# A change to a kernel

A Trainium2 kernel in raw Bass. Each change is traced through the code before it is run; then its result is given, and at the end why.

## The inputs

From the reference program:

~~~python
kernel_name = 'mk_vit_tower_d2_tok_img768_r4_accd10'
~~~

The reference program's inputs, by name, type and shape:

~~~text
x: float32 [4, 3, 224, 224]
L0_tok_conv_w: float32 [192, 3, 4, 4]
L0_tok_conv_b: float32 [192]
L0_tok_k_w: float32 [96, 192]
L0_tok_k_b: float32 [96]
L0_tok_v_w: float32 [96, 192]
L0_tok_v_b: float32 [96]
L0_tok_q_w: float32 [96, 192]
L0_tok_q_b: float32 [96]
L0_tok_proj_w: float32 [192, 96]
L0_tok_proj_b: float32 [192]
L0_attn_Wq: float32 [192, 64]
L0_attn_Wk: float32 [192, 64]
L0_attn_Wv: float32 [192, 192]
L0_attn_Wf: float32 [192, 64]
L0_attn_bf: float32 [64]
L0_attn_Wo: float32 [192, 192]
L0_attn_gamma: float32 [192]
L0_attn_beta: float32 [192]
L0_ffn_w1: float32 [192, 96]
L0_ffn_b1: float32 [96]
L0_ffn_w2: float32 [96, 8]
L0_ffn_b2: float32 [8]
L0_ffn_down_w: float32 [8, 192, 256]
L0_ffn_down_b: float32 [8, 256]
L0_ffn_up_w: float32 [8, 256, 192]
L0_ffn_gamma: float32 [192]
L0_ffn_beta: float32 [192]
L1_attn_w_qkv: float32 [576, 192]
L1_attn_w_proj: float32 [192, 192]
L1_attn_b_proj: float32 [192]
L1_ffn_w_in: float32 [1024, 192]
L1_ffn_g_in: float32 [192]
L1_ffn_w_out: float32 [192, 512]
L1_ffn_g_out: float32 [512]
~~~

## The kernel

This version passes the check below. Parts that the changes do not touch are left out, as marked.

~~~python
from contextlib import ExitStack
import concourse.bass as bass
from concourse import mybir
F32 = mybir.dt.float32
F32R = mybir.dt.float32r
BF16 = mybir.dt.bfloat16
U32 = mybir.dt.uint32
I32 = mybir.dt.int32
ACT = mybir.ActivationFunctionType
ALU = mybir.AluOpType
AX = mybir.AxisListType
B = 4
TOK = 3136
D = 192
KC = 96
T = 112
TPI = TOK // T
NT = B * TPI
CH = 448
TPC = CH // T
# ... lines 21 to 35 left out
Y_SLOT = 7
REST_UNIT = 18
# ... lines 38 to 43 stand in the diff
def allocator(nc, ctx, held=None):
    def sb(name, shape, dt=F32):
        return ctx.enter_context(nc.sbuf_tensor(name, shape, dt))
    def ps(name, shape, dt=F32):
        return ctx.enter_context(nc.psum_tensor(name, shape, dt))
    def sem(name):
        s = ctx.enter_context(nc.semaphore(name))
        if held is not None:
            held.append(s)
        return s
    return sb, ps, sem
def mixer_phase(nc, ins, h, bns, eye, held):
    with ExitStack() as ctx:
        sb, ps, sem = allocator(nc, ctx, held)
# ... lines 58 to 87 left out
        w_in = sem("w_in")
# ... lines 89 to 99 left out
        y_out = sem("y_out")
# ... lines 101 to 111 left out
        dvec = sem("dvec")
        proj_rden = sem("proj_rden")
        stat_out = sem("stat_out")
# ... lines 115 to 146 left out
        def _(pool):
# ... lines 148 to 153 left out
            def split(b):
# ... lines 155 to 197 left out
        def _(pe):
# ... lines 199 to 232 left out
            def shift(g):
# ... lines 234 to 436 left out
def finish_stats(nc, name, bns, mean, rstd, vtok, eps, held=(), own=None):
    with ExitStack() as ctx:
        sb, ps, sem = allocator(nc, ctx, own)
# ... lines 440 to 457 left out
        def _(dve):
            nc.vector.tensor_tensor(mean[:], bns[:, :, 1], bns[:, :, 4], ALU.add).then_inc(done, 1)
            nc.vector.tensor_tensor(dif[:], bns[:, :, 1], bns[:, :, 4], ALU.subtract).then_inc(done, 1)
            nc.vector.tensor_tensor(var[:], bns[:, :, 2], bns[:, :, 5], ALU.add).then_inc(done, 1)
            dve.wait_ge(done, 3)
            nc.vector.tensor_scalar(mean[:], mean[:], 0.5, None, ALU.mult).then_inc(done, 1)
# ... lines 464 to 471 left out
            def link(ins):
                count[0] = count[0] + 1
                ins.then_inc(done, 1)
                dve.wait_ge(done, count[0])
# ... lines 476 to 482 stand in the diff
    VS = D + 2
    G3 = 3
    with ExitStack() as ctx:
        sb, ps, sem = allocator(nc, ctx, held)
# ... lines 487 to 490 left out
        wo = sb("wo", [KC, 2, D])
        betb = sb("betb", [KC, 2, T])
        brow = sb("brow2", [T, D])
        gam = sb("gam", [KC, 2])
# ... lines 495 to 516 left out
        bn = sb("bn2", [T, TPC, 6])
# ... lines 518 to 520 left out
        nT = sb("nT2", [KC, 2, CH])
        w1 = sb("w1_3", [KC, 2, KC])
        b1 = sb("b1_3", [KC, 1])
        w2 = sb("w2_3", [KC + 1, E])
        earlier = sb("before3", [T, T], F32R)
        all_rows = sb("ones3", [T, T], F32R)
        number = sb("number3", [T, E])
# ... lines 528 to 537 stand in the diff
        ex = sb("ex", [T, TPC, E])
        peak = sb("peak3", [T, TPC, 1])
        total = sb("total3", [T, TPC, 1])
        both = sb("both3", [T, TPC, 1])
        top = sb("top3", [T, TPC, E])
# ... lines 543 to 549 left out
        idx = [sb(f"idx3_{i}", [T, TPC * 2], U32) for i in range(G3)]
# ... lines 551 to 566 left out
        prt = pat[0:KC, 0:CH]
        plg = pat[:, CH:CH + TPC * E]
        prk = pat[:, 0:(TPC + 1) * E]
        names = ("w_in", "w_ready", "brow_mm", "minus_out", "xn_ready", "xtr_mm", "xn_half", "xH_out", "xL_out", "wx_in", "wx_high", "wx_low", "qk_mm", "ff_mm", "v_mm",
                 "v_out", "bias_out", "ntr_mm", "nT_out", "wo_mm", "h_out", "gate_in", "gate_out", "elu_in", "elu_out",
                 "cum_out", "dec_out", "qk_out", "ktr_mm", "ktok_out", "at_mm", "at_out", "st_mm", "snap_out",
                 "num_mm", "hhc", "hh_out", "agg_out", "rst_out", "h_half", "dvec", "poolc")
# ... lines 574 to 580 stand in the diff
        NR = 7
        def here(g):
            return 0 <= g < NC
        @block.sync
        def _(sp):
            sp.dma_start(wx[:], ins["wx"]).then_inc(S["wx_in"], 16)
            for dst, name in ((bff, "bff"), (gam, "gam2"),
                              (bet, "bet2"), (sgn, "sgn"), (mask, "mask")):
                sp.dma_start(dst[:], ins[name]).then_inc(S["w_in"], 16)
            sp.dma_start(wo[:], ins["wo2"]).then_inc(S["w_in"], 16)
            for dst, name in ((w1[:], "w1"), (b1[:], "b1"), (w2[:], "w2"), (before[:], "before"),
                              (number[:], "number"), (region[:], "region"), (steps[:], "steps")):
                sp.dma_start(dst, ins[name]).then_inc(R["w_in"], 16)
            for half in range(2):
                sp.dma_start(down[:, :, 2 + half, :].bitcast(F32), ins["down"][:, half]).then_inc(down_in[half], 16)
            sp.wait_ge(R["w_ready"], 2)
            for n in range(E - 1):
                r0 = E * REGION + n * CH
                sp.dma_start(rows_in[r0:r0 + CH].rearrange("(p q) d -> p (q d)", p=T), zero[:]).then_inc(
                    R["filled"], 16)
            sp.wait_ge(R["map_out"], 1)
            for e in range(E):
                r0 = sp.value_load(fill[0:1, e:e + 1], min_val=0, max_val=ROWS - CH)
                sp.dma_start(rows_in[bass.ds(r0, CH)].rearrange("(p q) d -> p (q d)", p=T), zero[:]).then_inc(
                    R["filled"], 16)
            sp.wait_ge(R["filled"], 16 * (2 * E - 1))
        @block.gpsimd
        def _(pool):
            for n, (buf, value) in enumerate(((ones[:], 1.0), (eps5[:], 1e-5), (mhalf[:], -0.5),
                                              (vt[:, :, D:V1], 1.0), (qt[M:128], 0.0), (kt[M:128], 0.0),
# ... lines 611 to 617 stand in the diff
                if g:
                    pool.wait_ge(S["rst_out"], g)
                pool.wait_ge(S["agg_out"], g + 1)
# ... lines 621 to 623 left out
            def factor_route(r):
                if r:
                    pool.wait_ge(R["rstd_out"], r)
                pool.wait_ge(R["agg_out"], r + 1)
                nc.gpsimd.tensor_tensor(veps3[:], agg3[:, :, 1], eps5[:], ALU.add).then_inc(R["veps_out"], 1)
# ... lines 629 to 649 stand in the diff
                    pool.wait_ge(R["high"], 2)
                    nc.gpsimd.memset(down[64:128, :, 3, :].bitcast(F32), 0.0).then_inc(R["cleared"], 1)
                    pool.wait_ge(R["cleared"], 1)
            pool.wait_ge(R["split"], 2)
            for i in range(G3):
                pool.wait_ge(scattered[i], 16 * 2 * TPC * len(range(i, NC, G3)))
        @block.tensor
        def _(pe):
            pe.wait_ge(S["w_in"], 16 * 6)
            pe.wait_ge(S["w_ready"], 8)
# ... lines 660 to 662 left out
            pe.wait_ge(S["w_ready"], 9)
# ... lines 664 to 666 left out
            pe.wait_ge(S["w_ready"], 10)
            def transpose_x(g):
# ... lines 669 to 675 left out
                mm.then_inc(S["xtr_mm"], 1)
            def project(g):
                pe.wait_ge(S["xL_out"], g + 1)
# ... lines 679 to 686 left out
            def values(g):
# ... lines 688 to 690 left out
                for q in range(TPC):
                    ts = slice(q * T, (q + 1) * T)
# ... lines 693 to 822 left out
        def _(act):
            nc.scalar.preload_act_table_set("natural_log_exp_and_others")
            act.wait_ge(S["minus_out"], 1)
            def normalise(g, tiles):
                if 0 in tiles and g >= 2:
                    act.wait_ge(S["xtr_mm"], g - 1)
                for q in tiles:
                    t = g * TPC + q
                    ac = nc.scalar.activation(xn[g % 2][:, q, 0:D], h[:, t, :], ACT.Identity, bias=minus[:, t:t + 1],
# ... lines 832 to 836 left out
            def normalise_route(r, tiles):
# ... lines 838 to 842 left out
                for q in tiles:
                    t = r * TPC + q
                    ac = nc.scalar.activation(x[:, q, 0:D], h[:, t, :], ACT.Identity, bias=minus[:, t:t + 1],
# ... lines 846 to 864 left out
            def gate(g):
# ... lines 866 to 891 left out
            def high(half):
# ... lines 893 to 946 left out
        def _(dve):
# ... lines 948 to 951 left out
            for c in range(2):
                ts = nc.vector.tensor_scalar(betb[:, c, :], ones[0:KC, 0:T], bet[:, c:c + 1], None, ALU.mult)
# ... lines 954 to 956 left out
            for c in range(2):
                ts = nc.vector.tensor_scalar(wo[:, c, :], wo[:, c, :], gam[:, c:c + 1], None, ALU.mult)
            ts.then_inc(S["w_ready"], 1)
            dve.wait_ge(S["brow_mm"], 2)
            for c in range(2):
                ts = nc.vector.scalar_tensor_tensor(wo[:, c, :], pqk[0:KC, 0:D], -1.0 / D, wo[:, c, :],
# ... lines 963 to 969 left out
            def sums_out(g):
                dve.wait_ge(S["num_mm"], g + 1)
                two = [pvo[:, i, 0:2 * VS].rearrange("p (q v) -> p q v", q=2) for i in range(2)]
                for i in range(2):
                    ts = nc.vector.tensor_scalar(den[:, 2 * i:2 * i + 2, :], two[i][:, :, D:V1], 1e-6, None, ALU.add)
# ... lines 975 to 978 left out
                for q in range(TPC):
                    ts = nc.vector.tensor_scalar(hh[:, q, :], two[q // 2][:, q % 2, 0:D], den[:, q, :], None, ALU.mult)
                ts.then_inc(S["hh_out"], 1)
            def sums_stats(g, tiles):
                dve.wait_ge(S["hh_out"], g + 1)
                for q in tiles:
                    bs = nc.vector.bn_stats(bn[:, q, :], hh[:, q, :])
# ... lines 986 to 992 left out
            def gate_in(g):
                dve.wait_ge(S["ff_mm"], g + 1)
                nc.vector.tensor_scalar(gates[:], pff[:, 0:CH], bff[:], ZMIN, ALU.add, ALU.max).then_inc(S["gate_in"], 1)
# ... lines 996 to 1003 left out
                nc.vector.tensor_copy(tail[:], cum[:, CH - 1:CH]).then_inc(S["dvec"], 1)
# ... lines 1005 to 1008 left out
                nc.vector.scalar_tensor_tensor(elu[:], pqk[:, 0:CH], 0.0, elu[:], ALU.max, ALU.add).then_inc(S["dvec"], 1)
# ... lines 1010 to 1031 left out
            def take_stats(g):
                dve.wait_ge(S["bias_out"], g + 1)
                for q in range(TPC):
                    bs = nc.vector.bn_stats(bns[:, g * TPC + q, :], h[:, g * TPC + q, :])
                bs.then_inc(R["stat_out"], 1)
                dve.wait_ge(R["stat_out"], g + 1)
                for q in range(TPC):
                    ag = nc.vector.bn_aggr(agg3[:, q, :], bns[:, g * TPC + q, :])
                ag.then_inc(R["agg_out"], 1)
            def offset(r):
                dve.wait_ge(R["rstd_out"], r + 1)
                ts = slice(r * TPC, (r + 1) * TPC)
# ... lines 1044 to 1046 left out
            def link(ins):
                links[0] = links[0] + 1
                ins.then_inc(R["dvec"], 1)
                dve.wait_ge(R["dvec"], links[0])
# ... lines 1051 to 1057 left out
            def largest(r):
                dve.wait_ge(R["ex_out"], r + 1)
                nc.vector.tensor_reduce(total[:, :, 0], ex[:], AX.X, ALU.add)
                for q in range(TPC):
                    mx = nc.vector.max(top[:, q, :], ex[:, q, :])
                link(mx)
                nc.vector.tensor_tensor(both[:], top[:, :, 0:1], top[:, :, 1:2], ALU.add)
            def choose(r):
                for q in range(TPC):
                    mx = nc.vector.max_index(which[:, q, :], top[:, q, :], ex[:, q, :])
                link(mx)
                link(nc.vector.tensor_tensor(pick[:], number[:].unsqueeze(1).unsqueeze(1).broadcast_to([T, TPC, 2, E]),
                                             which[:, :, 0:2].unsqueeze(3).broadcast_to([T, TPC, 2, E]), ALU.is_equal))
                nc.vector.tensor_tensor(sel[:], pick[:, :, 0, :], pick[:, :, 1, :], ALU.add).then_inc(R["sel_out"], 1)
# ... lines 1072 to 1079 stand in the diff
                                        run[:].unsqueeze(1).broadcast_to([T, TPC, E]), ALU.add).then_inc(R["pos_out"], 1)
                dve.wait_ge(R["pos_out"], r + 1)
                nc.vector.tensor_tensor(run[:], prk[:, TPC * E:(TPC + 1) * E], run[:], ALU.add).then_inc(R["rank_out"], 1)
            def places(r):
                link(nc.vector.tensor_tensor(spot[:], pick[:], pos[:].unsqueeze(2).broadcast_to([T, TPC, 2, E]), ALU.mult))
                link(nc.vector.tensor_reduce(row[:], spot[:].rearrange("p q k e -> p (q k) e"), AX.X, ALU.add))
                nc.vector.tensor_copy(idx[r % G3][:], row[:]).then_inc(R["idx_out"], 1)
                link(nc.vector.tensor_copy(slot[:, r * 2 * TPC:(r + 1) * 2 * TPC], row[:]))
            def split_low(half):
                rows = slice(0, 64 if half == 1 else 128)
                dve.wait_ge(R["high"], half + 1)
                lo = down[rows, :, 2 + half, :]
                nc.vector.tensor_tensor(lo, lo.bitcast(F32), down[rows, :, half, :].bitcast(F32),
                                        ALU.subtract).then_inc(R["split"], 1)
            def map_tiles():
                nc.vector.tensor_copy(fill[:], run[0:1]).then_inc(R["map_out"], 1)
# ... lines 1096 to 1107 left out
                nc.vector.tensor_scalar(tile_e[:], which_e[:], float(E - 1), None, ALU.min).then_inc(R["map_out"], 1)
                link(nc.vector.tensor_tensor(gone_t[:], steps[0:1], gone_t[:], ALU.subtract))
                link(nc.vector.tensor_scalar(which_e[:], which_e[:], float(REGION), None, ALU.mult))
                nc.vector.scalar_tensor_tensor(tile_r[:], gone_t[:], float(CH), which_e[:], ALU.mult,
                                               ALU.add).then_inc(R["map_out"], 1)
# ... lines 1113 to 1125 left out
            dve.wait_ge(R["w_in"], 16 * NR)
# ... lines 1127 to 1129 left out
            for g in range(NC + 3):
# ... lines 1131 to 1147 left out
                    sums_out(g)
                if here(g - 1):
# ... lines 1150 to 1155 stand in the diff
                    gate_in(g + 1)
                    elu_in(g + 1)
# ... lines 1158 to 1166 left out
                if here(g + 1):
                    q_and_k(g + 1)
# ... lines 1169 to 1182 stand in the diff
        with ExitStack() as inner:
            sbi, _, _ = allocator(nc, inner)
            tile_e = sbi("tile_e", [1, 64], I32)
# ... lines 1186 to 1203 stand in the diff
        z = [sb(f"z3_{m}", [128, CH]) for m in range(2)]
        zh = [[sb(f"zh{i}{m}", [128, CH], F32R) for m in range(2)] for i in range(2)]
        zl = [[sb(f"zl{i}{m}", [128, CH], F32R) for m in range(2)] for i in range(2)]
        yb = [sb(f"yb3_{i}", [T, TPC, D]) for i in range(2)]
        moved = sb("moved3", [T, NT * 2])
        jump = [sb(f"jump3_{i}", [T, NT * 2]) for i in range(2)]
# ... lines 1210 to 1216 stand in the diff
        wd_in = [sem(f"wd_in{i}_3b") for i in range(2)]
        up_in = [sem(f"up_in{i}_3b") for i in range(2)]
        block = ctx.enter_context(nc.Block())
        def tiles(eng, tile):
# ... lines 1221 to 1225 left out
            for t in (NTILE - 2, NTILE - 1):
                tile(t, t % 2, t // 2, last=(t == NTILE - 1), enter=False)
        def after(t, n):
            return not isinstance(t, int) or t >= n
        @block.sync
        def _(sp):
            sp.dma_start(downb[:], ins["downb"]).then_inc(S["w_in"], 16)
            def rows(ap, t):
                r0 = sp.value_load(tile_r[0:1, bass.ds(t, 1)], min_val=0, max_val=ROWS - CH)
                return ap[bass.ds(r0, CH)].rearrange("(p q) d -> p (q d)", p=T)
            def load(t, i):
                src = rows(rows_in, t)
# ... lines 1238 to 1243 stand in the diff
                src = down[:].bitcast(F32)[:, bass.ds(e, 1)].rearrange("p e w d -> p (e w d)")
                if after(t, 2):
                    sp.wait_ge(S["w_in"], 16)
                    sp.wait_ge(S["down_mm"], 2 * t - 2)
                sp.dma_start(wd[i][:].bitcast(F32).rearrange("p w d -> p (w d)"), src).then_inc(wd_in[i], 16)
            def tile(t, i, n, last=False, enter=True):
# ... lines 1250 to 1265 left out
        def _(pe):
            def expert(t):
                return pe.value_load(tile_e[0:1, bass.ds(t, 1)], min_val=0, max_val=E - 1)
            def front(t, i, n):
                pe.wait_ge(x_in[i], 16 * (n + 1))
                if not isinstance(t, int) or t > 0:
                    pe.wait_ge(S["xL_out"], t)
# ... lines 1273 to 1275 left out
                mm.then_inc(S["xtr_mm"], 1)
            def down_product(t, i, n):
                pe.wait_ge(wd_in[i], 16 * (n + 1))
                pe.wait_ge(S["xL_out"], t + 1)
                for m in range(2):
                    if not isinstance(t, int) or t > 0:
                        pe.wait_ge(S["z_out"], 2 * t - 1 + m)
# ... lines 1283 to 1314 left out
        def _(act):
# ... lines 1316 to 1322 left out
            def gelu(t, i):
                e = act.value_load(tile_e[0:1, bass.ds(t, 1)], min_val=0, max_val=E - 1)
                for m in range(2):
                    bias = downb[:, bass.ds(2 * e + m, 1)]
# ... lines 1327 to 1329 left out
                    act.wait_ge(S["down_mm"], 2 * t + m + 1)
                    nc.scalar.activation(z[m][:], pz[m][:, 0:CH], ACT.Gelu, bias=bias)
                    nc.scalar.activation(zh[i][m][:], pz[m][:, 0:CH], ACT.Gelu, bias=bias).then_inc(S["z_out"], 1)
            def store(t, i):
                act.wait_ge(S["w_in"], 16)
                act.wait_ge(S["y_out"], 2 * t + 2)
                act.dma_start(rows_out[bass.ds(t * CH, CH)].rearrange("(p q) d -> p (q d)", p=T),
                              yb[i][:].rearrange("p q d -> p (q d)")).then_inc(y_store[i], 16)
# ... lines 1338 to 1343 left out
            def high(half):
                act.wait_ge(up_in[half], 16)
                nc.scalar.copy(uph[:, half * E:(half + 1) * E, :],
                               upl[:, half * E:(half + 1) * E, :].bitcast(F32)).then_inc(S["high"], 1)
# ... lines 1348 to 1354 left out
        def _(pool):
            def tile(t, i, n, last=False, enter=True):
                for m in range(2):
                    if m or not isinstance(t, int) or t > 0:
                        pool.wait_ge(S["zl_out"], 2 * t + m)
                    pool.wait_ge(S["z_out"], 2 * t + m + 1)
                    nc.gpsimd.tensor_tensor(zl[i][m][:], z[m][:], zh[i][m][:].bitcast(F32),
                                            ALU.subtract).then_inc(S["zl_out"], 1)
            tiles(pool, tile)
        @block.vector
        def _(dve):
            def take_low(t, i):
                dve.wait_ge(S["xT_out"], t + 1)
# ... lines 1368 to 1380 stand in the diff
                    step[0] = step[0] + 1
                    ins.then_inc(S["dvec"], 1)
                    dve.wait_ge(S["dvec"], step[0])
                link(nc.vector.tensor_scalar(moved[:], slot[:], float(REGION), shift[:, 1:2], ALU.is_ge, ALU.mult))
                for e in range(2, E):
                    nc.vector.tensor_scalar(jump[e % 2][:], slot[:], float(e * REGION), shift[:, e:e + 1], ALU.is_ge,
                                            ALU.mult).then_inc(S["dvec"], 1)
                    step[0] = step[0] + 1
                    dve.wait_ge(S["dvec"], step[0])
                    link(nc.vector.tensor_tensor(moved[:], moved[:], jump[e % 2][:], ALU.add))
                nc.vector.tensor_tensor(place[:], slot[:], moved[:], ALU.add)
            def tile(t, i, n, last=False, enter=True):
                if not last:
# ... lines 1394 to 1399 stand in the diff
                dve.wait_ge(S["high"], half + 1)
                lo = upl[:, half * E:(half + 1) * E, :]
# ... lines 1402 to 1412 stand in the diff
    COLS = (slice(0, 128), slice(128, D))
    ROWS4 = (128, RB)
    with ExitStack() as ctx:
        sb, ps, sem = allocator(nc, ctx)
        gam = sb("gam3", [T, D])
# ... lines 1418 to 1425 stand in the diff
        veps = sb("veps3", [T, TPC])
        rst = sb("rst3", [T, TPC])
        off = sb("off3", [T, TPC])
# ... lines 1429 to 1452 left out
        kvT = [sb(f"kvT4_{i}", [r, r]) for i, r in enumerate(ROWS4)]
        m1 = sb("m1_4", [128, 2, D])
        wimg = sb("wimg4", [128, 2, D])
        ptr = ps("ptr4", [128, 2, 512])
# ... lines 1457 to 1463 stand in the diff
                 "wi_mm", "wi_out", "o_mm", "h_out", "dvec", "split")
        S = {n: sem(f"{n}_4") for n in names}
# ... lines 1466 to 1472 stand in the diff
        def _(sp):
            sp.dma_start(gam[:], ins["gam3"]).then_inc(S["e_in"], 16)
            sp.dma_start(bet[:], ins["bet3"]).then_inc(S["e_in"], 16)
            for dst, name in ((wT[:], "wT4"), (wq[:], "wq4"), (wpT[:], "wpT4"), (heads[:], "heads"),
                              (wimg[RB:RB + 1, 1, :], "bproj4")):
                sp.dma_start(dst, ins[name]).then_inc(S["w_in"], 16)
        @block.gpsimd
        def _(pool):
            for n, (buf, value) in enumerate(((eps5[:], 1e-5), (mhalf[:], -0.5), (xTB[RB:RB + 1], 1.0),
# ... lines 1482 to 1496 stand in the diff
                pool.wait_ge(S["veps_out"], g + 1)
# ... lines 1498 to 1500 left out
            def factor4(g):
# ... lines 1502 to 1505 left out
                    pool.wait_ge(S["xn_ready"], g)
# ... lines 1507 to 1517 stand in the diff
        def _(pe):
            pe.wait_ge(S["w_in"], 16 * NW)
            pe.wait_ge(S["w_ready"], 4)
            def transposes(g):
                pe.wait_ge(S["xn_ready"], g + 1)
                if g:
                    pe.wait_ge(S["xT_out"], g)
                    pe.wait_ge(S["xL_out"], g)
                for q in range(TPC):
                    for i in range(2):
                        mm = pe.transpose(ptr[:, i, q * T:(q + 1) * T], xn[g % 2][:, q, i * 128:(i + 1) * 128],
                                          eye[0:T, 0:T])
                mm.then_inc(S["xtr_mm"], 1)
# ... lines 1531 to 1539 left out
            def q_and_k(g, b, c):
                for m in range(3):
                    if m == 0:
                        pe.wait_ge(S["xL_out"], g + 1)
# ... lines 1544 to 1557 left out
            def map_out(n):
                if n % CPI == 0:
                    pe.wait_ge(S["wi_out"], n // CPI + 1)
                for r in range(2):
                    pe.wait_ge(S["h_out"], 2 * n + r + 1)
                    for i in range(2):
                        ts = slice((2 * r + i) * T, (2 * r + i + 1) * T)
# ... lines 1565 to 1607 left out
            for s in range(NC):
# ... lines 1609 to 1623 left out
                if s == 0:
                    pe.wait_ge(S["split"], 4)
                q_and_k(s, b, c)
            turn_gram(B - 1)
            map_out(NC - LATE)
            keys_map(B - 1)
            map_out(NC - LATE + 1)
# ... lines 1631 to 1633 left out
            for n in range(NC - LATE + 2, NC):
                map_out(n)
        @block.scalar
        def _(act):
            nc.scalar.preload_act_table(ACT.Abs)
# ... lines 1639 to 1645 stand in the diff
                act.wait_ge(S["off_out"], g + 1)
# ... lines 1647 to 1653 stand in the diff
                act.wait_ge(S["off4_out"], g + 1)
                if g >= 2:
                    act.wait_ge(S["g_mm"], g - 1)
                for cols, src in ((slice(0, D), slice(0, D)), (slice(D, 256), slice(128, D))):
                    for q in range(TPC):
                        t = g * TPC + q
                        ac = nc.scalar.activation(xn[g % 2][:, q, cols], h[:, t, src], ACT.Identity,
                                                  bias=off4[:, q:q + 1], scale=rst4[:, q:q + 1])
                ac.then_inc(S["xn_ready"], 1)
            def high(g):
                act.wait_ge(S["xtr_mm"], g + 1)
                nc.scalar.copy(xh[:, :, :], ptr[:, :, 0:CH]).then_inc(S["xH_out"], 1)
            def copies(g):
                if g >= RING:
                    act.wait_ge(S["o_mm"], 2 * (g - RING) + 2)
                act.wait_ge(S["xL_out"], g + 1)
                nc.scalar.copy(xTA[:, g % RING, :], ptr[:, 0, 0:CH])
                nc.scalar.copy(xTB[0:RB, g % RING, :], ptr[0:RB, 1, 0:CH]).then_inc(S["xT_out"], 1)
# ... lines 1672 to 1677 left out
            for s in range(-LEAD, NC):
                b, c = divmod(s, CPI)
                if s >= 0:
                    high(s)
                if here(s + 2):
                    rows_normed(s + 2)
                if here(s + 1):
                    normalise(s + 1)
# ... lines 1686 to 1693 stand in the diff
                        act.wait_ge(S["g_mm"], CPI * (b + 1))
                        if b:
                            act.wait_ge(S["t2_mm"], b)
                        nc.scalar.copy(gsb[:, 0, :], pg[0][:, 0:D])
# ... lines 1698 to 1718 stand in the diff
                    ag = nc.vector.bn_aggr(agg[:, q, :], bn[:, q, :])
                ag.then_inc(S["agg_out"], 1)
            def offset(g):
                dve.wait_ge(S["rst_out"], g + 1)
                nc.vector.scalar_tensor_tensor(off[:], agg[:, :, 0], -1.0, rst[:], ALU.mult,
                                               ALU.mult).then_inc(S["off_out"], 1)
            def add_moe(g):
                hs = h[:, g * TPC:(g + 1) * TPC, :]
                dve.wait_ge(S["nrm_out"], g + 1)
                nc.vector.tensor_tensor(yf[:], yf[:], gam[:].unsqueeze(1).broadcast_to([T, TPC, D]),
# ... lines 1729 to 1732 left out
                nc.vector.tensor_tensor(hs, hs, yf[:], ALU.add).then_inc(S["hm_out"], 1)
                dve.wait_ge(S["hm_out"], g + 1)
                for q in range(TPC):
                    bs = nc.vector.bn_stats(bn4[:, q, :], h[:, g * TPC + q, :])
                bs.then_inc(S["stat4_out"], 1)
# ... lines 1738 to 1745 left out
            def low(g):
                dve.wait_ge(S["xH_out"], g + 1)
                nc.vector.tensor_tensor(xl[:], ptr[:, 0, 0:CH], xh[:, 0, :].bitcast(F32), ALU.subtract)
                nc.vector.tensor_tensor(xh[64:128, 1, :], ptr[64:128, 1, 0:CH], xh[64:128, 1, :].bitcast(F32),
                                        ALU.subtract).then_inc(S["xL_out"], 1)
# ... lines 1751 to 1767 left out
            def link(ins):
                links[0] = links[0] + 1
                ins.then_inc(S["dvec"], 1)
                dve.wait_ge(S["dvec"], links[0])
# ... lines 1772 to 1792 left out
            def map_projected(b):
                dve.wait_ge(S["m1_mm"], b + 1)
                for i, r in enumerate(ROWS4):
                    ts = nc.vector.tensor_scalar(m1[0:r, i, :], two(i, D), scale[0:r, i:i + 1], None, ALU.mult)
                ts.then_inc(S["m1_out"], 1)
# ... lines 1798 to 1802 left out
            def split_weights():
                for dst, src in ((slice(0, D), slice(0, D)), (slice(D, 256), slice(D + 128, 2 * D)),
                                 (slice(256, 2 * D), slice(D, D + 128))):
                    nc.vector.tensor_copy(wh[:, :, dst], wT[:, :, src]).then_inc(S["split"], 1)
                dve.wait_ge(S["split"], 3)
# ... lines 1808 to 1812 left out
                tt.then_inc(S["split"], 1)
            dve.sem_inc(S["h_out"], 2)
            dve.wait_ge(S["w_in"], 16 * NW)
            split_weights()
            dve.wait_ge(S["e_in"], 32)
            for s in range(-3, NC):
# ... lines 1819 to 1825 left out
                if s >= CPI and c == 0:
                    gram_turned(b - 1)
# ... lines 1828 to 1834 stand in the diff
                    map_projected(b - 1)
                if here(s + 2):
# ... lines 1837 to 1856 left out
def bit_ffn_phase(nc, ins, h, bns, mean, rstd, var, eye, out):
    HID = 512
    MAGIC = 12582912.0
    with ExitStack() as ctx:
        sb, ps, sem = allocator(nc, ctx)
# ... lines 1862 to 1877 left out
        xr = sb("xr5", [T, TPC, D])
# ... lines 1879 to 1886 left out
        yg = sb("yg5", [T, TPC, HID])
# ... lines 1888 to 1905 left out
        S = {n: sem(f"{n}_5") for n in names}
# ... lines 1907 to 2004 left out
        def _(act):
# ... lines 2006 to 2024 left out
            def scaled_y(g):
                act.wait_ge(S["s2_out"], g + 1)
                for q in (0, 1):
                    ac = nc.scalar.activation(yr[:, q, :], yg[:, q, :], ACT.Copy, bias=MAGIC, scale=s2[:, q:q + 1])
# ... lines 2029 to 2062 left out
        def _(dve):
# ... lines 2064 to 2073 left out
            def link(ins):
                step[0] = step[0] + 1
                ins.then_inc(S["dvec"], 1)
                dve.wait_ge(S["dvec"], step[0])
# ... lines 2078 to 2084 left out
            nc.vector.tensor_tensor(fac[:], fac[:], rstd[:], ALU.mult).then_inc(S["w_ready"], 1)
# ... lines 2086 to 2099 left out
            nc.vector.tensor_scalar(winq[:], win[:], -1.0, None, ALU.max).then_inc(S["w_ready"], 1)
            link(nc.vector.tensor_scalar(wout[:], wout[:], wsc[:, 3:4], MAGIC, ALU.mult, ALU.add))
            link(nc.vector.tensor_scalar(wout[:], wout[:], MAGIC, 1.0, ALU.subtract, ALU.min))
            nc.vector.tensor_scalar(woutq[:], wout[:], -1.0, None, ALU.max).then_inc(S["w_ready"], 1)
# ... lines 2104 to 2162 left out
            def result(g, pair):
# ... lines 2164 to 2167 left out
                for i in range(2):
                    q = 2 * pair + i
                    st = nc.vector.scalar_tensor_tensor(ho[:, q, :], po[:, i * D:(i + 1) * D], d2[:, q:q + 1],
# ... lines 2171 to 2196 left out
def vit_tower(nc, ins, out):
    with ExitStack() as ctx:
        sb, ps, sem = allocator(nc, ctx)
        h = sb("h", [T, NT, D])
        bns = sb("bns", [T, NT, 6])
        eye = sb("eye", [128, 128])
        mean = sb("mean", [T, NT])
        rstd = sb("rstd", [T, NT])
        var = sb("var", [T, NT])
        minus = sb("minus", [T, NT])
        scattered = [sem(f"scattered{i}_3") for i in range(3)]
# ... lines 2208 to 2280 left out
    arrays, ins = {}, {}
# ... lines 2282 to 2284 left out
        ins[name] = nc.dram_tensor(f"in_{name}", a.shape, mybir.dt.from_np(a.dtype), kind="ExternalInput").ap()
# ... lines 2286 to 2289 left out
~~~

## The check

Each version is built for the chip and then run in the instruction-level simulator with its race detector on. The run must end, and the outputs must be finite and agree with the reference within bounds. A version can fail by a data race, a semaphore race, a deadlock, NaN or inf, wrong values, a read of memory that it has not written, or a refusal by the build. The simulator fills memory that was never written with NaN and refuses most reads of bytes that still belong to an earlier tile. The race detector takes semaphore waits and drains, with what follows from them, as order. Queue order serves between TensorE's matmuls and transposes, except in the row-tile case below; on another engine it does not order a compute instruction's write after an earlier compute instruction's read, whatever the distance. It also counts as data races, when nothing orders them, two engines on one PSUM bank and 32-partition quadrant, reads included; two matmuls from different row tiles of one tiling mode into one bank and quadrant; and two Pool instructions in which different Q7 cores both read or both write the same 16 partitions, the cores being counted from each operand's start partition. A wait on an engine's compute instruction covers its earlier compute instructions. Most reads of SBUF or PSUM bytes last written under another tensor's name are refused, padding included.

## Change 1, to the kernel above

~~~diff
--- before.py
+++ after.py
@@ -38,6 +38,7 @@
 SLOTS = 13
 E = 8
 HID = 256
+ROW = 260
 REGION = TOK * B + CH
 NTILE = 2 * TOK * B // CH + E - 1
 ROWS = E * REGION + (E - 1) * CH
@@ -476,7 +477,7 @@
             dve.wait_ge(ready, 1)
             dve.wait_ge(rooted, 1)
             inverse_root(nc, dve, link, rstd[:], var[:], root[:], dif[:])
-def attend_route_phase(nc, ins, h, bns, mean, rstd, minus, eye, held, gate, slot, shift, tile_e, tile_r, down,
+def attend_route_phase(nc, ins, h, bns, mean, rstd, minus, eye, held, slot, shift, tile_e, tile_r, down,
                        rows_in, scattered):
     M = 64
     V1 = D + 1
@@ -528,10 +529,11 @@
         before = sb("before_in3", [T, T])
         region = sb("region3", [T, E])
         steps = sb("steps3", [T, 64])
-        zero = sb("zero3", [T, TPC * 256])
+        zero = sb("zero3", [T, TPC * ROW])
         agg3 = sb("agg3r", [T, TPC, 2])
         veps3 = sb("veps3r", [T, TPC])
-        xr = [sb(f"xr3_{i}", [T, TPC, 256]) for i in range(G3)]
+        xr = [sb(f"xr3_{i}", [T, TPC, ROW]) for i in range(G3)]
+        gate = [sb(f"gate3_{i}", [T, TPC, 2]) for i in range(2)]
         xrT = sb("xrT3", [KC, 2, CH])
         r1 = sb("r1", [KC + 1, CH])
         lg = sb("lg", [T, TPC, E])
@@ -574,7 +576,8 @@
         S = {n: sem(f"{n}_2") for n in names}
         route_names = ("w_in", "w_ready", "down_in", "high", "split", "cleared", "ranks_ready", "stat_out", "agg_out", "veps_out", "rstd_out", "off_out",
                        "half_out", "xr_ready", "rtr_mm", "rT_out", "r1_mm", "r1_out", "lg_mm", "mx_out", "lg_out",
-                       "ex_out", "sel_out", "rank_mm", "pos_out", "rank_out", "idx_out", "dvec", "map_out", "filled")
+                       "ex_out", "sel_out", "rank_mm", "pos_out", "rank_out", "idx_out", "dvec", "map_out", "filled",
+                       "gate_out", "gate_in")
         R = {n: sem(f"{n}_3") for n in route_names}
         down_in = [sem(f"down_in{i}_3") for i in range(2)]
         block = ctx.enter_context(nc.Block())
@@ -611,7 +614,7 @@
                                               (ktok[:, :, M:128], 0.0))):
                 nc.gpsimd.memset(buf, value).then_inc(S["w_ready"], 1)
                 pool.wait_ge(S["w_ready"], n + 1)
-            for n, (buf, value) in enumerate(((r1[KC:KC + 1], 1.0), (zero[:], 0.0))):
+            for n, (buf, value) in enumerate(((r1[KC:KC + 1], 1.0), (zero[:], 0.0), *((x[:, :, 256:ROW], 0.0) for x in xr))):
                 nc.gpsimd.memset(buf, value).then_inc(R["w_ready"], 1)
                 pool.wait_ge(R["w_ready"], n + 1)
             def factor(g):
@@ -629,21 +632,25 @@
                 pool.wait_ge(R["veps_out"], r + 1)
                 nc.gpsimd.tensor_tensor(rstd[:, r * TPC:(r + 1) * TPC], veps3[:], mhalf[:], ALU.pow).then_inc(
                     R["rstd_out"], 1)
-            def scatter(r, tiles):
-                if 0 in tiles:
-                    pool.wait_ge(R["idx_out"], r + 1)
-                for q in tiles:
-                    for k in range(2):
-                        nc.gpsimd.indirect_dma_start(
-                            rows_in, bass.IndirectOffsetOnAxis(ap=idx[r % G3][:, 2 * q + k:2 * q + k + 1], axis=0),
-                            xr[r % G3][:, q, :], None).then_inc(scattered[r % G3], 16)
+            def scatter(r, k):
+                pool.wait_ge(R["gate_out"], r + 1)
+                pool.wait_ge(R["xr_ready"], r + 1)
+                if k:
+                    pool.wait_ge(scattered[r % G3], 16 * (2 * TPC * (r // G3) + TPC))
+                nc.gpsimd.tensor_copy(xr[r % G3][:, :, 256:257], gate[r % 2][:, :, k:k + 1]).then_inc(R["gate_in"], 1)
+                pool.wait_ge(R["gate_in"], 2 * r + k + 1)
+                pool.wait_ge(R["idx_out"], r + 1)
+                for q in range(TPC):
+                    nc.gpsimd.indirect_dma_start(
+                        rows_in, bass.IndirectOffsetOnAxis(ap=idx[r % G3][:, 2 * q + k:2 * q + k + 1], axis=0),
+                        xr[r % G3][:, q, :], None).then_inc(scattered[r % G3], 16)
             for g in range(NC + 4):
                 if here(g - 4):
-                    scatter(g - 4, (0, 1))
+                    scatter(g - 4, 0)
                 if here(g - 1):
                     factor(g - 1)
                 if here(g - 4):
-                    scatter(g - 4, (2, 3))
+                    scatter(g - 4, 1)
                 if here(g - 1):
                     factor_route(g - 1)
                 if g == NC + 2:
@@ -1072,8 +1079,10 @@
             def share(r):
                 link(nc.vector.scalar_tensor_tensor(both[:], total[:], 1e-8, both[:], ALU.mult, ALU.add))
                 link(nc.vector.reciprocal(both[:], both[:]))
-                link(nc.vector.tensor_tensor(gate[:, r * TPC:(r + 1) * TPC, :], top[:, :, 0:2],
-                                             both[:].broadcast_to([T, TPC, 2]), ALU.mult))
+                if r >= 2:
+                    dve.wait_ge(R["gate_in"], 2 * r - 2)
+                nc.vector.tensor_tensor(gate[r % 2][:], top[:, :, 0:2], both[:].broadcast_to([T, TPC, 2]),
+                                        ALU.mult).then_inc(R["gate_out"], 1)
             def take_rank(r):
                 dve.wait_ge(R["rank_mm"], r + 1)
                 nc.vector.tensor_tensor(pos[:], prk[:, 0:TPC * E].rearrange("p (q e) -> p q e", e=E),
@@ -1150,6 +1159,7 @@
                     offset(g - 1)
                 if here(g - 3):
                     places(g - 3)
+                    share(g - 3)
                 if g == NC + 2:
                     map_tiles()
                 if here(g + 1):
@@ -1169,14 +1179,11 @@
                 if here(g):
                     sums_stats(g, (2, 3))
                     sums_aggr(g)
-                if here(g - 3):
-                    share(g - 3)
 def expert_phases(nc, ins, h, bns, mean, rstd, minus, eye, held, scattered):
     with ExitStack() as ctx:
         sb, ps, sem = allocator(nc, ctx)
-        rows_in = nc.dram_tensor("rows_in", [ROWS, 256], F32, kind="Internal").ap()
+        rows_in = nc.dram_tensor("rows_in", [ROWS, ROW], F32, kind="Internal").ap()
         rows_out = nc.dram_tensor("rows_out", [NTILE * CH, D], F32, kind="Internal").ap()
-        gate = sb("gate3", [T, NT, 2])
         slot = sb("slot3", [T, NT * 2])
         place = sb("place3", [T, NT * 2], U32)
         shift = sb("shift3", [T, E])
@@ -1186,18 +1193,19 @@
             tile_r = sbi("tile_r", [1, 64], I32)
             down = sbi("down", [128, E, 4, HID], F32R)
             route_sems = []
-            attend_route_phase(nc, ins, h, bns, mean, rstd, minus, eye, route_sems, gate, slot, shift, tile_e, tile_r,
+            attend_route_phase(nc, ins, h, bns, mean, rstd, minus, eye, route_sems, slot, shift, tile_e, tile_r,
                                down, rows_in, scattered)
             tile_phase(nc, ins, eye, down, slot, place, shift, tile_e, tile_r, rows_in, rows_out,
                        held + route_sems)
-        linear_attention_phase(nc, ins, h, bns, rstd, minus, eye, gate, place, rows_out)
+        linear_attention_phase(nc, ins, h, bns, rstd, minus, eye, place, rows_out)
 def tile_phase(nc, ins, eye, down, slot, place, shift, tile_e, tile_r, rows_in, rows_out, held):
     with ExitStack() as ctx:
         sb, ps, sem = allocator(nc, ctx)
         uph = sb("uph", [128, E * 2, D], F32R)
         upl = sb("upl", [128, E * 2, D], F32R)
         downb = sb("downb", [128, 2 * E])
-        xb = [sb(f"xb3_{i}", [T, TPC, 256]) for i in range(2)]
+        xb = [sb(f"xb3_{i}", [T, TPC, ROW]) for i in range(2)]
+        gate = [sb(f"gate3b_{i}", [T, TPC, 1]) for i in range(2)]
         xth = [sb(f"xth3b_{i}", [128, 2, CH], F32R) for i in range(2)]
         xtl = [sb(f"xtl3b_{i}", [128, CH], F32R) for i in range(2)]
         wd = [sb(f"wd3_{i}", [128, 4, HID], F32R) for i in range(2)]
@@ -1210,7 +1218,7 @@
         ptr = ps("ptr3b", [128, 2, 512])
         pz = [ps(f"pz{m}", [128, 512]) for m in range(2)]
         py = [ps(f"py3_{i}", [T, 2, 512]) for i in range(2)]
-        names = ("w_in", "xtr_mm", "xT_out", "xL_out", "down_mm", "z_out", "zl_out", "up_mm", "y_out", "dvec", "high", "split")
+        names = ("w_in", "xtr_mm", "xT_out", "xL_out", "down_mm", "z_out", "zl_out", "up_mm", "y_out", "dvec", "high", "split", "gate_out")
         S = {n: sem(f"{n}_3b") for n in names}
         x_in = [sem(f"x_in{i}_3b") for i in range(2)]
         y_store = [sem(f"y_store{i}_3b") for i in range(2)]
@@ -1238,6 +1246,7 @@
                 if after(t, 2):
                     sp.wait_ge(S["w_in"], 16)
                     sp.wait_ge(S["xtr_mm"], t - 1)
+                    sp.wait_ge(S["gate_out"], t - 1)
                 sp.dma_start(xb[i][:].rearrange("p q d -> p (q d)"), src).then_inc(x_in[i], 16)
             def load_down(t, i):
                 e = sp.value_load(tile_e[0:1, bass.ds(t, 1)], min_val=0, max_val=E - 1)
@@ -1368,13 +1377,21 @@
                 nc.vector.tensor_tensor(xtl[i][:], ptr[:, 0, 0:CH], xth[i][:, 0, :].bitcast(F32), ALU.subtract)
                 nc.vector.tensor_tensor(xth[i][64:128, 1, :], ptr[64:128, 1, 0:CH], xth[i][64:128, 1, :].bitcast(F32),
                                         ALU.subtract).then_inc(S["xL_out"], 1)
+            def take_gate(t, i):
+                dve.wait_ge(S["xtr_mm"], t + 1)
+                if not isinstance(t, int) or t >= 2:
+                    dve.wait_ge(S["y_out"], 2 * t - 2)
+                nc.vector.tensor_copy(gate[i][:], xb[i][:, :, 256:257]).then_inc(S["gate_out"], 1)
             def take_y(t, i, n):
+                dve.wait_ge(S["gate_out"], t + 1)
                 if not isinstance(t, int) or t >= 2:
                     dve.wait_ge(y_store[i], 16 * n)
                 for pair in range(2):
                     dve.wait_ge(S["up_mm"], 2 * t + pair + 1)
-                    nc.vector.tensor_copy(yb[i][:, 2 * pair:2 * pair + 2, :].rearrange("p q d -> p (q d)"),
-                                          py[i][:, pair, 0:2 * D]).then_inc(S["y_out"], 1)
+                    for q in (2 * pair, 2 * pair + 1):
+                        ts = nc.vector.tensor_scalar(yb[i][:, q, :], py[i][:, pair, (q % 2) * D:(q % 2 + 1) * D],
+                                                     gate[i][:, q, :], None, ALU.mult)
+                    ts.then_inc(S["y_out"], 1)
             def compact():
                 step = [0]
                 def link(ins):
@@ -1394,6 +1411,8 @@
                     take_low(t + 1, 1 - i)
                 if not isinstance(t, int) or t > 0:
                     take_y(t - 1, 1 - i, n + i - 1)
+                if not last:
+                    take_gate(t + 1, 1 - i)
                 if isinstance(t, int) and t == 2:
                     compact()
             def split_low(half):
@@ -1402,11 +1421,12 @@
                 nc.vector.tensor_tensor(lo, lo.bitcast(F32), uph[:, half * E:(half + 1) * E, :].bitcast(F32),
                                         ALU.subtract).then_inc(S["split"], 1)
             take_low(0, 0)
+            take_gate(0, 0)
             split_low(0)
             split_low(1)
             tiles(dve, tile)
             take_y(NTILE - 1, (NTILE - 1) % 2, (NTILE - 1) // 2)
-def linear_attention_phase(nc, ins, h, bns, rstd, minus, eye, gate, place, rows_out):
+def linear_attention_phase(nc, ins, h, bns, rstd, minus, eye, place, rows_out):
     RB = D - 128
     LATE = CPI + 2
     RING = LATE + 1
@@ -1418,8 +1438,7 @@
         bet = sb("bet3", [T, D])
         eps5 = sb("eps5_3", [T, TPC])
         mhalf = sb("mhalf_3", [T, TPC])
-        yg = [sb(f"yg3_{i}", [T, TPC, 2, D]) for i in range(2)]
-        acc = [sb(f"acc3_{i}", [T, TPC, D]) for i in range(3)]
+        acc = [sb(f"acc3_{i}", [T, TPC, D]) for i in range(4)]
         yf = sb("yf3", [T, TPC, D])
         bn = sb("bn3", [T, TPC, 6])
         agg = sb("agg3", [T, TPC, 2])
@@ -1457,7 +1476,7 @@
         pqk = [ps(f"pqk4_{i}", [128, 512]) for i in range(2)]
         pg = [ps(f"pg4_{i}", [128, 512]) for i in range(2)]
         po = ps("po4", [T, 2, 512])
-        names = ("e_in", "w_in", "w_ready", "xa_out", "half_out", "acc_out", "stat_out", "agg_out", "veps_out",
+        names = ("e_in", "w_in", "w_ready", "xa_out", "stat_out", "agg_out", "veps_out",
                  "rst_out", "off_out", "nrm_out", "dvec3", "hm_out", "stat4_out", "agg4_out", "veps4_out", "rst4_out",
                  "off4_out", "xn_ready", "xtr_mm", "xH_out", "xL_out", "xT_out", "qk_mm", "b_sum", "a_sum",
                  "g_mm", "g_out", "gt_mm", "gt_out", "t2_mm", "t2_out", "kv_mm", "kv_out", "m1_mm", "m1_out",
@@ -1466,7 +1485,7 @@
         gathered = [sem(f"gathered{i}_4") for i in range(2)]
         block = ctx.enter_context(nc.Block())
         NW = 5
-        LEAD = 4
+        LEAD = 5
         def here(g):
             return 0 <= g < NC
         @block.sync
@@ -1482,15 +1501,16 @@
                                               (wl[64:128, 1, :].bitcast(F32), 0.0))):
                 nc.gpsimd.memset(buf, value).then_inc(S["w_ready"], 1)
                 pool.wait_ge(S["w_ready"], n + 1)
-            def gather_rows(g, tiles):
-                if 0 in tiles and g >= 2:
-                    pool.wait_ge(S["acc_out"], g - 1)
-                for q in tiles:
-                    for k in range(2):
-                        c = g * 2 * TPC + 2 * q + k
-                        nc.gpsimd.indirect_dma_start(yg[g % 2][:, q, k, :], None, rows_out,
-                                                     bass.IndirectOffsetOnAxis(ap=place[:, c:c + 1], axis=0)
-                                                     ).then_inc(gathered[g % 2], 16)
+            def gather_rows(g, k):
+                if k:
+                    pool.wait_ge(gathered[g % 2], 16 * (2 * TPC * (g // 2) + TPC))
+                else:
+                    pool.wait_ge(S["xa_out"], g + 1)
+                for q in range(TPC):
+                    c = g * 2 * TPC + 2 * q + k
+                    nc.gpsimd.indirect_dma_start(acc[g % 4][:, q, :], None, rows_out,
+                                                 bass.IndirectOffsetOnAxis(ap=place[:, c:c + 1], axis=0),
+                                                 compute_op=ALU.add).then_inc(gathered[g % 2], 16)
             def factor(g):
                 pool.wait_ge(S["agg_out"], g + 1)
                 nc.gpsimd.tensor_tensor(veps[:], agg[:, :, 1], eps5[:], ALU.add).then_inc(S["veps_out"], 1)
@@ -1507,11 +1527,11 @@
                 nc.gpsimd.tensor_tensor(rst4[:], veps4[:], mhalf[:], ALU.pow).then_inc(S["rst4_out"], 1)
             for s in range(-LEAD, NC):
                 if here(s + 4):
-                    gather_rows(s + 4, (0, 1, 2))
+                    gather_rows(s + 4, 0)
                 if here(s + 3):
                     factor(s + 3)
                 if here(s + 4):
-                    gather_rows(s + 4, (3,))
+                    gather_rows(s + 4, 1)
                 if here(s + 2):
                     factor4(s + 2)
         @block.tensor
@@ -1639,7 +1659,7 @@
             def rows_entered(g):
                 for q in range(TPC):
                     t = g * TPC + q
-                    ac = nc.scalar.activation(acc[g % 3][:, q, :], h[:, t, :], ACT.Identity, bias=minus[:, t:t + 1],
+                    ac = nc.scalar.activation(acc[g % 4][:, q, :], h[:, t, :], ACT.Identity, bias=minus[:, t:t + 1],
                                               scale=rstd[:, t:t + 1])
                 ac.then_inc(S["xa_out"], 1)
             def rows_normed(g):
@@ -1647,7 +1667,7 @@
                 if g:
                     act.wait_ge(S["hm_out"], g)
                 for q in range(TPC):
-                    ac = nc.scalar.activation(yf[:, q, :], acc[g % 3][:, q, :], ACT.Identity, bias=off[:, q:q + 1],
+                    ac = nc.scalar.activation(yf[:, q, :], acc[g % 4][:, q, :], ACT.Identity, bias=off[:, q:q + 1],
                                               scale=rst[:, q:q + 1])
                 ac.then_inc(S["nrm_out"], 1)
             def normalise(g):
@@ -1686,8 +1706,8 @@
                 if s >= 0:
                     copies(s)
                     magnitudes(s, c, 0)
-                if here(s + 4):
-                    rows_entered(s + 4)
+                if here(s + 5):
+                    rows_entered(s + 5)
                 if s >= 0:
                     magnitudes(s, c, 2)
                     if c == CPI - 1:
@@ -1698,21 +1718,10 @@
                         nc.scalar.copy(gsb[0:RB, 1, 128:D], pg[1][0:RB, 0:RB]).then_inc(S["g_out"], 1)
         @block.vector
         def _(dve):
-            def add_experts(g):
-                dve.wait_ge(S["xa_out"], g + 1)
+            def take_experts(g):
                 dve.wait_ge(gathered[g % 2], 16 * 2 * TPC * (g // 2 + 1))
-                for k in range(2):
-                    for q in range(TPC):
-                        st = nc.vector.scalar_tensor_tensor(acc[g % 3][:, q, :], yg[g % 2][:, q, k, :],
-                                                            gate[:, g * TPC + q, k:k + 1], acc[g % 3][:, q, :],
-                                                            ALU.mult, ALU.add)
-                    if k == 0:
-                        st.then_inc(S["half_out"], 1)
-                        dve.wait_ge(S["half_out"], g + 1)
-                st.then_inc(S["acc_out"], 1)
-                dve.wait_ge(S["acc_out"], g + 1)
-                for q in range(TPC):
-                    bs = nc.vector.bn_stats(bn[:, q, :], acc[g % 3][:, q, :])
+                for q in range(TPC):
+                    bs = nc.vector.bn_stats(bn[:, q, :], acc[g % 4][:, q, :])
                 bs.then_inc(S["stat_out"], 1)
                 dve.wait_ge(S["stat_out"], g + 1)
                 for q in range(TPC):
@@ -1828,7 +1837,7 @@
                 if here(s + 2):
                     offset(s + 2)
                 if here(s + 3):
-                    add_experts(s + 3)
+                    take_experts(s + 3)
                 if s >= CPI and c == 0:
                     keys_mapped(b - 1)
                 if s >= CPI and c == 1:
~~~

### Trace

1. The hunks, in order.
- `ROW = 260`: rows grow from 256 to 260 floats (1040 bytes).
- `attend_route_phase` loses `gate`; `zero`, `xr` widen to ROW; local `gate[2]` of [112, 4, 2].
- New semaphores `R["gate_out"]`, `R["gate_in"]`.
- Pool memsets: three more, on `xr[i][:, :, 256:260]`, counted on `R["w_ready"]`.
- `scatter(r, k)`: copies gate k into column 256 of `xr[r % 3]`, then four scatters; touches `scattered`, `idx`, `xr_ready`.
- `share` writes `gate[r % 2]`, signals `gate_out`, and moves directly behind `places`.
- `rows_in` widens; the global `gate3` goes.
- `tile_phase`: `xb` widens, `gate[2]`, `S["gate_out"]`, a wait in `load`, `take_gate`, `take_y` as `tensor_scalar`.
- Linear attention: `yg` goes, `acc` has 4 slots, `LEAD = 5`, gathers add into `acc[g % 4]`, `rows_entered(s + 5)`, `take_experts`; `half_out`, `acc_out` go.

2. Constants: TPI = 28, NT = 112, TPC = 4, so NC = 28 chunks; NTILE = 56 + 7 = 63.

3. `R["w_ready"]` now reaches 5. Does `sp.wait_ge(R["w_ready"], 2)` still mean `zero` is written? Each memset is followed by `pool.wait_ge(R["w_ready"], n + 1)`, and `zero` is still n = 1, so value 2 has one meaning. The pads are written by Pool before any scatter, under `xr`'s own name. SBUF growth: `zero` 64 bytes, `xr` 192, gates 64, less 896 for `gate3`: a net fall.

4. Order inside `scatter`. For r = 0: k = 0 copies, waits `gate_in` 1, issues four DMAs (64). k = 1 waits `scattered[0]` ≥ 16·(0 + 4) = 64, the full count of all that was issued, then overwrites column 256. For r = 27: slot 0, 16·(72 + 4) = 1216, again everything issued. The final wait is still 128 per chunk.
Does the k = 0 copy of r = 3 overwrite column 256 while the k = 1 DMAs of r = 0 still read it? It sits behind `pool.wait_ge(R["xr_ready"], r + 1)`. The ScalarE writer of `xr[r % 3]` must itself follow those DMAs; that wait is in lines 838–842, left out.
The copy has source and destination both starting at partition 0, so each Q7 core keeps its 16 partitions, and `gate_in` separates successive copies.

5. `gate[r % 2]` rotation. `share(2)` waits `gate_in` ≥ 2, both copies of r = 0; `share(27)` waits 52, both of r = 25. Deadlock? `scatter(0, 1)` runs in Pool trip 4 and needs `gate_out` 1 (DVE trip 3); `share(2)` is in DVE trip 5. Pool trip 4 also needs `agg_out` 4 from `sums_aggr(3)`, DVE trip 3. No cycle.

6. The moved `share` against its neighbours. It reads `top`, `total`, `both`, written by `largest`. The place of `largest` and `choose` in the trip is left out (1131–1147, 1158–1166). `places(g - 3)` needs `pos` from `take_rank`, which follows `choose` and `largest` of that chunk, so the inputs exist. `both` is written without a link in `largest`; `link(mx)` in `choose` covers it as an earlier instruction.
The last instruction of `share` lost its `link`. Is the next write of `top` by `largest(r + 1)` ordered after this read of `top` and `both`? Queue order does not serve. DVE never waits on `gate_out`. A later DVE wait on its own later instruction would cover it: `gate_in(g + 1)` and `elu_in(g + 1)` increment `S["dvec"]`, with the waits in left-out lines (996–1010); `places` of the next trip links before the next `share`. In the last trips `here(g + 1)` is false from g = 27, where `share(24)` to `share(27)` run; `sums_stats(27)` waits `hh_out` on an instruction issued before `share`, but also holds lines 986–992, left out. For g = 28, 29 the routing functions remain; `take_rank` waits `pos_out` on its own instruction, and lines 1051–1057 precede `largest`. Their order is not printed, so this stays open as a possibility.

7. Tile phase, `xb`. `take_gate(t)` waits `xtr_mm` ≥ t + 1; `front` waits `x_in[i]` before the transposes, so the load is covered. `load(t)` waits `gate_out` ≥ t − 1, the copy of tile t − 2 from the same slot. Column 256 of every loaded row was written by a scatter or by a `zero` fill of ROW width.
`gate[i]` reuse: in `tile(1)`, `take_y(0)` gives `y_out` 2, then `take_gate(2)` waits 2·2 − 2 = 2. In a dynamic trip the wait is unconditional; `take_gate(1)` runs in `tile(0)`, where an int t skips it and a dynamic one waits for 0. `take_y(t)` waits `gate_out` ≥ t + 1; the last, t = 62, needs 63, given in `tile(61)`. Cycle test: `take_gate(t + 1)` needs the transposes that `take_low(t + 1)` already passed. The operands are one PSUM tensor input and a [112, 1] SBUF pointer scalar, which VectorE may take. Zero-filled rows get gate 0 and finite output.

8. `acc` rotation. `rows_entered(g)` at s = g − 5 overwrites the slot of g − 4, with no wait printed. `rows_normed(g − 4)` read that slot at s = g − 6 on ScalarE itself. What orders the write? In trip g − 5, `normalise(s + 1)` = `normalise(g − 4)` comes first and waits `off4_out` ≥ g − 3, which follows from `add_moe(g − 4)`, which waits `nrm_out` ≥ g − 3. For g = 4: s = −1, `normalise(0)` runs. For g = 27: s = 22, `normalise(23)`. That chain also covers the `bn_stats` reads and gathers of g − 4. Closed.

9. Accumulating gathers. k = 0 waits `xa_out` ≥ g + 1; k = 1 waits the full first half. The Trainium skill, DMA: Bandwidth & Descriptors, says accumulation needs the GpSimd queue and that two accumulates on the same bytes must be separated by the first one's semaphore; both hold, the four q ranges being disjoint. Values: acc = normed x + gate0·y0 + gate1·y1, as before.

10. `gathered` counts. `take_experts(0)` waits for 128. Can increments of g = 2 mix in? `gather_rows(2, 0)` is issued in Pool trip −2, after `factor(0)` in trip −3, which waits `agg_out` ≥ 1, given after DVE passed that wait. So the removed `acc_out` wait is replaced by `factor(g − 2)`. The k = 1 wait for g = 2 is 16·12 = 192, all issued. Deadlock test: `rows_entered(0)` at s = −5 needs nothing, and `rows_entered(g)` needs chunk g − 4, whose Pool work lies in earlier trips. Pool trip −5 is empty. The removed DVE wait on `xa_out` follows through the gather's issue.

11. Weighing. No printed line gives a certain fault. The possible one is the unlinked read of `top` and `both` in `share`, which depends on unprinted order and is likely covered by the many DVE self-waits. The riskiest new access is the ScalarE write to `acc[g % 4]`, closed by `act.wait_ge(S["off4_out"], g + 1)` in `normalise`. The forecast is a pass.

Verdict before the run: it passes the check (chance of passing: 62 in 100).

### Result

The version passed the check. It also gave the right result on a Trainium2 chip.

## Why change 1 passed

A near version read memory that it had not written, or went out of bounds:

~~~text
RuntimeError: Attempt to read data for sbuf tensor xr3_0 (id: 101) accessed memory that's partially uninitialized
~~~

From that version to this one:

~~~diff
--- before.py
+++ after.py
@@ -615,5 +615,5 @@
                 nc.gpsimd.memset(buf, value).then_inc(S["w_ready"], 1)
                 pool.wait_ge(S["w_ready"], n + 1)
-            for n, (buf, value) in enumerate(((r1[KC:KC + 1], 1.0), (zero[:], 0.0))):
+            for n, (buf, value) in enumerate(((r1[KC:KC + 1], 1.0), (zero[:], 0.0), *((x[:, :, 256:ROW], 0.0) for x in xr))):
                 nc.gpsimd.memset(buf, value).then_inc(R["w_ready"], 1)
                 pool.wait_ge(R["w_ready"], n + 1)
~~~

The change widens `xr` from 256 to `ROW = 260` columns, and every scatter reads a whole row, `xr[r % G3][:, q, :]`. Of the four new columns only one gets data: `nc.gpsimd.tensor_copy(xr[r % G3][:, :, 256:257], gate[r % 2][:, :, k:k + 1])`. No other printed line writes columns 257 to 259 except the memsets `*((x[:, :, 256:ROW], 0.0) for x in xr)`. Each memset is followed by `pool.wait_ge(R["w_ready"], n + 1)`, so the padding is written, under the name of `xr` itself, before Pool reaches the first copy or scatter.

The near version lacks exactly these memsets, and its run stopped on a read of "sbuf tensor xr3_0" that was "partially uninitialized". The message does not name the instruction. It is likely the first scatter, `scatter(0, 0)`, which reads slot 0 with columns 0 to 256 written and 257 to 259 not.

The rule comes from the check and the message: most reads of bytes never written are refused, padding included, even when no result uses them. The kernel before the change needed no such memset, because its rows had no columns beyond 256. The near version on a chip: not run.

The trace in hindsight. One clause of step 6 is not borne out by the printed code. It says that `gate_in` and `elu_in` increment `S["dvec"]`, but the printed line of `gate_in` increments `S["gate_in"]`. The printed increments of `S["dvec"]` on the writes of `tail` and `elu` follow left-out lines, so the function that holds them is not shown. Step 3 decided the case: it found the pads "written by Pool before any scatter, under `xr`'s own name", the very lines the near version lacks. Step 11 did not rank this place and named the write to `acc[g % 4]` as riskiest; the near run points at the `xr` padding instead. Step 4 (ScalarE's wait before rewriting `xr`) and step 6 (the unlinked read of `top` and `both` in `share`) rested on left-out lines. Both accesses stand in the passing version, and the race detector reported neither, which settles them for the check without showing which waits order them.

To carry over. When a change widens a tile that a DMA moves as whole rows, list every added column and find its writer under that tile's name before the first transfer, padding columns included.
